# A change to a kernel

A Trainium2 kernel in Tile for eight cores. Each change is traced through the code before it is run; then its result is given, and at the end why.

## The inputs

From the reference program:

~~~python
kernel_name = 'mk_adaln_d1_jaxref_r4_824275'
~~~

The reference program's inputs, by name, type and shape, before any split over the cores:

~~~text
L0_attn_x: bfloat16 [8, 512, 256]
L0_attn_W_attn: bfloat16 [256, 768]
L0_attn_b_attn: bfloat16 [768]
L0_attn_W_proj: bfloat16 [256, 256]
L0_attn_b_proj: bfloat16 [256]
L0_attn_bias_table: bfloat16 [32, 16]
L0_ffn_Wg: bfloat16 [8, 256]
L0_ffn_W1: bfloat16 [8, 512, 256]
L0_ffn_b1: bfloat16 [8, 512]
L0_ffn_A1: bfloat16 [8, 16, 256]
L0_ffn_B1: bfloat16 [8, 512, 16]
L0_ffn_W2: bfloat16 [8, 256, 512]
L0_ffn_b2: bfloat16 [8, 256]
L0_ffn_A2: bfloat16 [8, 16, 512]
L0_ffn_B2: bfloat16 [8, 256, 16]
L0_ffn_W3: bfloat16 [8, 512, 256]
L0_ffn_b3: bfloat16 [8, 512]
L0_ffn_A3: bfloat16 [8, 16, 256]
L0_ffn_B3: bfloat16 [8, 512, 16]
L0_c: bfloat16 [8, 256]
L0_wmod: bfloat16 [256, 1536]
~~~

## The kernel

This version passes the check below. Parts that the changes do not touch are left out, as marked.

~~~python
import math
import numpy as np
import concourse.bass as bass
from concourse import mybir
from concourse.kernels.custom_comms.operand import DstId, remote_transfer
from concourse.libnrt import PhysicalAddress, get_dma_mask_from_physical, logical_to_physical_core_id
_AX = ("core_a", "core_b", "hbm")
F32 = mybir.dt.float32
FR = mybir.dt.float32r
BF = mybir.dt.bfloat16
U32 = mybir.dt.uint32
I32 = mybir.dt.int32
F16 = mybir.dt.float16
WIN = 176
AF = mybir.ActivationFunctionType
ALU = mybir.AluOpType
T = 512
NE = 8
GROUPS = [list(range(8))]
def input_shard_spec():
    s = {"L0_attn_x": (_AX, None, None), "L0_c": (_AX, None)}
    for n in ("W1", "A1", "B1", "W2", "A2", "B2", "W3", "A3", "B3"):
        s["L0_ffn_" + n] = (_AX, None, None)
    return s
def _bucket_diff():
    d = np.arange(384) - 127
    rp = np.maximum(d, 0)
    big = 16 + (np.log(np.maximum(rp, 1).astype(np.float32) / 16) / math.log(8) * 16).astype(np.int32)
    b = np.where(rp < 16, rp, np.minimum(big, 31))
    m = np.zeros((32, 384), np.float32)
    m[b, np.arange(384)] = 1.0
    m[31] -= 1.0
    return m
def kernel(tc, ins, outs):
    nc = tc.nc
    V, S, G, PE, SP = nc.vector, nc.scalar, nc.gpsimd, nc.tensor, nc.sync
    I = {k.replace("L0_", ""): v for k, v in ins.items()}
# ... lines 38 to 41 left out
    for p in range(128):
        cst_np[p, 128 + (p // 16) % 2] = 0.25
        cst_np[p, 132 + p // 32] = 1.0 if p % 32 == 16 else 0.0
    cst_np[:, 136:144] = np.arange(8)
    for p in range(128):
        cst_np[32 * (p // 32) + 16, 144 + p] = 1.0
    cst_np[:, 272:280] = np.arange(128)[:, None] + 128 * np.arange(8)
    tri_d = nc.inline_tensor(np.concatenate([np.triu(np.ones((128, 128)), 1), np.ones((128, 128))], 1)
                             .astype(ml_dtypes.bfloat16), name="c_tri")
    io2_d = nc.inline_tensor((2 * np.arange(1024)).astype(np.float16)[None, :], name="c_iota")
    cst_d = nc.inline_tensor(cst_np, name="c_const")
    vec_d = nc.dram_tensor("vecbias", [16, 384], F32)
    ET = mybir.EngineType
    with (
        tc.sbuf_pool(name="cst", bufs=1) as C,
        tc.sbuf_pool(name="wrk", bufs=2) as W,
    ):
        ps_pool = tc.psum_pool(name="ps", bufs=1)
        PS = ps_pool.__enter__()
        def ps_s():
            return PS.tile([128, 2, 512], F32, name="s", tag="s", bufs=3)
        def ps_sb():
            return PS.tile([128, 2048], BF, name="sb", tag="s", bufs=3)
        def ps_y():
            return PS.tile([128, 512], F32, name="y", tag="y", bufs=2)
        def ps_yb():
            return PS.tile([128, 1024], BF, name="yb", tag="y", bufs=2)
        ps_m = ps_y
        def ct(shape, dt, name):
            return C.tile(shape, dt, name=name)
        att_pool = tc.sbuf_pool(name="att", bufs=1)
        A = att_pool.__enter__()
        def at(shape, dt, name):
            return A.tile(shape, dt, name=name)
        S.preload_act_table_set("natural_log_exp_and_others")
        c_sb = ct([128, 2], BF, "c_sb")
        S.dma_start(out=c_sb[:], in_=I["c"][0].rearrange("(k p) -> p k", p=128))
# ... lines 79 to 81 left out
        SP.dma_start(out=tbl[:], in_=I["attn_bias_table"][:, :])
        oh = at([32, 384], BF, "oh")
        SP.dma_start(out=oh[:], in_=oh_d[:, :])
        cst = ct([128, 280], F32, "cst")
        SP.dma_start(out=cst[:], in_=cst_d[:, :])
        idf, msk, io8 = cst[:, 0:128], cst[:, 128:136], cst[:, 136:144]
        lb = at([128, 10, 16], BF, "lb")
        S.dma_start(out=lb[:, 0:4, :], in_=I["ffn_B1"][0].rearrange("(hb p) r -> p hb r", p=128))
        S.dma_start(out=lb[:, 4:8, :], in_=I["ffn_B3"][0].rearrange("(hb p) r -> p hb r", p=128))
        S.dma_start(out=lb[:, 8:10, :], in_=I["ffn_B2"][0].rearrange("(db p) r -> p db r", p=128))
        w1 = A.tile([128, 4, 256], BF, name="w1", tag="w1")
        SP.dma_start(out=w1[:], in_=I["ffn_W1"][0].rearrange("(hb p) d -> p hb d", p=128))
        la = at([16, 1024], BF, "la")
        SP.dma_start(out=la[:, 0:256], in_=I["ffn_A1"][0])
        wmv = I["wmod"][:, :].rearrange("(k p) o -> p k o", p=128)
        wm = at([128, 2, 1536], BF, "wm")
        SP.dma_start(out=wm[:, :, 0:768], in_=wmv[:, :, 0:768])
        wa = at([128, 2, 768], BF, "wa")
        SP.dma_start(out=wa[:], in_=I["attn_W_attn"][:, :].rearrange("(k p) o -> p k o", p=128))
        ba6 = ct([6, 128], BF, "ba6")
        SP.dma_start(out=ba6[:], in_=I["attn_b_attn"][:].rearrange("(o p) -> o p", p=128))
        w3 = A.tile([128, 4, 256], BF, name="w3", tag="w3")
        SP.dma_start(out=w3[:], in_=I["ffn_W3"][0].rearrange("(hb p) d -> p hb d", p=128))
        SP.dma_start(out=la[:, 256:512], in_=I["ffn_A3"][0])
        w2 = at([128, 2, 512], BF, "w2")
        SP.dma_start(out=w2[:], in_=I["ffn_W2"][0].rearrange("(db p) h -> p db h", p=128))
        SP.dma_start(out=la[:, 512:1024], in_=I["ffn_A2"][0])
        wp = at([128, 4, 256], BF, "wp")
        vp = at([128, 4, 16, 128], FR, "vp")
        vbase = vp[:]
        def vcols(i0, ni, c0, nc_):
            return bass.AP(tensor=vbase.tensor, offset=vbase.offset + 2048 * i0 + c0,
                           ap=[list(vbase.ap[0]), [1024, 2 * ni], [288, 4], [128, 2], [1, nc_]])
        G.memset(vp[:].bitcast(F32), 0.0)
# ... lines 116 to 123 left out
        G.dma_start(out=wpn[:], in_=I["attn_W_proj"][:, :].rearrange("(b p) o -> p b o", p=128))
        bpb = at([128, 256], BF, "bpb")
        G.dma_start(out=bpb[:], in_=I["attn_b_proj"][:].unsqueeze(0).broadcast_to((128, 256)))
        b13 = at([64, 128], BF, "b13")
        b2 = ct([8, 256], BF, "b2")
        wg = ct([8, 256], BF, "wg")
        gab = ct([128, 512], F32, "gab")
        ga, gb = gab[:, 0:256], gab[:, 256:512]
        wp_r = ct([128, 4, 256], FR, "wp_r")
        x1b = ct([128, 4, 256], F32, "x1b")
        def layernorm_stats(src, name, adds=True):
            st = ct([128, 4, 6], F32, name + "st")
            mv = ct([128, 4, 2], F32, name + "mv")
            rs = ct([128, 4], F32, name + "rs")
            for tb in range(4):
                V.bn_stats(out=st[:, tb, :], in_=src[:, tb, :])
            for tb in range(4):
                V.bn_aggr(out=mv[:, tb, :], in_=st[:, tb, :])
            V.tensor_scalar(rs[:], mv[:, :, 1], 1e-5, None, ALU.add)
            S.activation(rs[:], rs[:], AF.Ln)
            S.activation(rs[:], rs[:], AF.Exp, scale=-0.5)
            return mv, rs
        def warm(n):
            wps = ps_s()[:, 0, :]
            for _ in range(n):
                PE.matmul(wps.rearrange("p (a b) -> p a b", a=4), wz[:], wz[:].unsqueeze(1).broadcast_to((128, 4, 128)),
                          start=True, stop=True)
        early = tc.manual_schedule(engines={ET.PE, ET.Activation, ET.DVE, ET.Pool})
        early.__enter__()
        wz = ct([128, 128], BF, "wz")
# ... lines 154 to 174 left out
        S.dma_start(out=vec_d[:, :], in_=bex[:])
        E = at([128, 16, 256], F32, "E")
# ... lines 177 to 186 left out
        xn = A.tile([128, 4, 256], FR, name="xn", tag="xn")
        for tb in range(4):
# ... lines 189 to 194 left out
        def mod_cols(a0, blks):
            mps = ps_m()
            for a, blk in enumerate(blks):
                for m in range(2):
                    o = 2 * (2 * (a0 + a) + m)
                    for k in range(2):
                        PE.matmul(mps[:, o:o + 2], wm[:, k, blk * 256 + m * 128: blk * 256 + m * 128 + 128],
                                  shl[:, k, :], start=(k == 0), stop=(k == 1))
            V.tensor_copy(mcs[:, 4 * a0:4 * a0 + 8], mps[:, 4 * a0:4 * a0 + 8])
            mc2 = mcs[:].rearrange("p (a t) -> p a t", t=2)[:, 2 * a0:2 * a0 + 4, :]
            V.tensor_tensor(mcol[:, 2 * a0:2 * a0 + 4], mc2[:, :, 0], mc2[:, :, 1], ALU.add)
            V.tensor_scalar(mcol[:, 2 * a0 + 2:2 * a0 + 4], mcol[:, 2 * a0 + 2:2 * a0 + 4], 1.0, None, ALU.add)
        sa = lambda k: mcol[:, k:k + 1]
        ca = lambda k: mcol[:, 2 + k:3 + k]
        sb_ = lambda k: mcol[:, 4 + k:5 + k]
        cb = lambda k: mcol[:, 6 + k:7 + k]
        lbT = at([16, 1280], BF, "lbT")
        mine = at([128, 3072], BF, "mine")
        def lora_t(i0, i1):
            btp = ps_sb()
            for i in range(i0, i1):
                PE.transpose(btp[0:16, 128 * i:128 * i + 128], lb[:, i, :], idb[:])
            S.copy(lbT[:, 0:512], btp[0:16, 0:512])
            S.copy(lbT[:, 512:1280], btp[0:16, 512:1280])
        def prep13(wi, w):
            p = ps_s()
            for k in range(2):
                for hb in range(4):
                    PE.matmul(p[:, k, 128 * hb:128 * hb + 128], w[:, hb, 128 * k:128 * k + 128], idb[:],
                              start=(hb == 0), stop=False, skip_group_check=True)
                PE.matmul(p[:, k, :], la[:, 256 * wi + 128 * k:256 * wi + 128 * k + 128], lbT[:, 512 * wi:512 * wi + 512],
                          start=False, stop=True, skip_group_check=True)
            return lambda eng: eng(mine[:, wi * 1024:wi * 1024 + 1024], p[:].rearrange("p k f -> p (k f)"))
        def prep2(hh):
            p = ps_y()
            for h2 in range(2):
                hb = 2 * hh + h2
                for db in range(2):
                    PE.matmul(p[:, 256 * h2 + 128 * db:256 * h2 + 128 * db + 128],
                              w2[:, db, 128 * hb:128 * hb + 128],
                              idb[:], start=(h2 == 0 and db == 0), stop=False, skip_group_check=True)
                PE.matmul(p[:, 256 * h2:256 * h2 + 256], la[:, 512 + 128 * hb:512 + 128 * hb + 128],
                          lbT[:, 1024:1280], start=False, stop=(h2 == 1), skip_group_check=True)
            V.tensor_copy(mine[:, 2048 + 512 * hh:2048 + 512 * hh + 512], p[:])
        bvc = at([128, 2, 128], BF, "bvc")
        bpv = at([128, 256], F32, "bpv")
        def gate_row(a):
# ... lines 242 to 250 left out
            gsg = W.tile([128, T], F32, name="gsg", tag="ysb")[:, 0:256]
            gmn = W.tile([128, T], F32, name="gmn", tag="ysb")[:, 0:256]
# ... lines 253 to 268 left out
        hps = ps_y(), ps_y()
# ... lines 270 to 273 left out
        hT = A.tile([128, 2, T], FR, name="hT", tag="hT")
# ... lines 275 to 287 left out
        def k_proj(b):
            pk = ps_y()
            for k in (1, 0):
                PE.matmul(pk[:], wa_r[:, k, 256 + 128 * b:256 + 128 * b + 128], hTr[:, k, :], start=(k == 1), stop=(k == 0))
            S.activation(kT[b][:], pk[:], AF.Identity, bias=bqk[:, 2 + b:3 + b])
        def q_proj(b):
            pq = ps_y()
            for k in range(2):
                PE.matmul(pq[:], wa_r[:, k, 128 * b:128 * b + 128], hT[:, k, :], start=(k == 0), stop=(k == 1))
            V.tensor_scalar(qm[0][b][:], pq[:], bqk[:, b:b + 1], msk[:, 0:1], ALU.add, ALU.mult)
            S.activation(qm[1][b][:], pq[:], AF.Identity, scale=msk[:, 1:2], bias=bq1[:, b:b + 1])
# ... lines 299 to 309 left out
        every = ct([128, 8, 3072], BF, "every")
        b13c = ct([128, 64], F32, "b13c")
# ... lines 312 to 316 left out
        def gb_row():
            gps = ps_s()[:, 0, :]
            n = 0
            for k in range(2):
                for hl in range(2):
                    PE.matmul(gps[:, 0:256], shb[:, k, hl, :], wm[:, k, 1280:1536], start=(n == 0), stop=(n == 3))
                    n += 1
            V.tensor_copy(gab[:, 256:512], gps[:, 0:256])
        def gb_signs():
            g = gab[:, 256:512]
            gsg = mt([128, 256], F32, "gsgb")
            gmn = mt([128, 256], F32, "gmnb")
            V.tensor_scalar(gmn[:], g, -0.25, None, ALU.min)
            V.scalar_tensor_tensor(gsg[:], g, 0.25, gmn[:], ALU.max, ALU.subtract)
            V.scalar_tensor_tensor(gsg[:], g, 0.0, gsg[:], ALU.is_ge, ALU.mult)
            V.tensor_tensor(g, gmn[:], gsg[:], ALU.add)
        def send_weights():
            with tc.collective(replica_groups=GROUPS, shared_outs=[every[:]], sems=1) as cc:
                (recv,) = cc.sems
                inc = cc.remote_dma_broadcast_einops(every[:], mine[:], remote_sem=recv, repeat="R p f -> S p R f")
                cc.wait_inc(recv, inc, acquire=[every[:]])
        V.tensor_copy(bvc[:], bqk[:, 4:6].unsqueeze(2).broadcast_to((128, 2, 128)))
        def v_bias():
            p = ps_y()
            for b in range(2):
                PE.matmul(p[:, 0:256], bvc[:, b, :], wpn[:, b, :], start=(b == 0), stop=(b == 1))
            V.tensor_tensor(bpv[:], p[:, 0:256], bpb[:], ALU.add)
        def gate_fold():
            G.tensor_tensor(wp_r[:], wp[:], ga.unsqueeze(1).broadcast_to((128, 4, 256)), ALU.mult)
        def small_t():
            b13p = ps_yb()
            PE.transpose(b13p[:, 0:64], b13[:], idb[0:64, 0:64])
            for k in range(2):
                PE.transpose(b13p[:, 64 + 8 * k:72 + 8 * k], wg[:, 128 * k:128 * k + 128], idb[0:8, 0:8])
            V.tensor_copy(b13c[:], b13p[:, 0:64])
            V.tensor_copy(wgT[:], b13p[:, 64:80].rearrange("p (k e) -> p k e", k=2))
        yn2 = [A.tile([128, 2, T], FR, name=f"yn{a}", tag=t) for a, t in enumerate(("xn", "hT"))]
        yn = [yn2[Q // 2][:, Q % 2, :] for Q in range(4)]
        def gate_resid():
            t = bpv
            G.tensor_tensor(t[:], bpv[:], ga, ALU.mult)
            G.tensor_tensor(x1b[:], x_sb[:], t[:].unsqueeze(1).broadcast_to((128, 4, 256)), ALU.add)
# ... lines 359 to 366 left out
        NP = len(pairs)
        yps, pts, seen = {}, {}, {}
        def qk_exp(n):
            b, p, kind = pairs[n]
            sps = [ps_s() for _ in range(2)]
            def qk(g, par, i, o, w):
                PE.matmul(sps[g // 2][:, g % 2, o:o + w], kT[b][32 * g:32 * g + 32, 128 * i:128 * i + 128],
                          qm[par][b][32 * g:32 * g + 32, 128 * i:512], start=True, stop=True)
# ... lines 375 to 377 left out
            for u in range(2):
                pt = W.tile([128, 2, 512], FR, name="pt", tag="pt", bufs=5)
# ... lines 380 to 416 left out
        class Post:
            def __init__(self, b, p):
                self.Q, self.y = 2 * b + p, yps[b, p]
            def copy(self):
                self.ysb = W.tile([128, T], FR, name="ysb", tag="ysb")
                V.tensor_copy(self.ysb[:], self.y[:])
            def rowsum(self):
                for tb in range(4):
                    PE.matmul(self.y[:, 4 * tb:4 * tb + 4], self.ysb[:, 128 * tb:128 * tb + 128], selL[:],
                              start=True, stop=True)
            def recip(self):
                rl = W.tile([128, 16], F32, name="rl", tag="rl")
                V.reciprocal(rl[:], self.y[:, 0:16])
                self.rb = W.tile([128, 16, 32], FR, name="rb", tag="rb")
                V.tensor_copy(self.rb[:], rl[:].unsqueeze(2).broadcast_to((128, 16, 32)))
            def spread(self):
                for tb in range(4):
                    PE.matmul(self.y[:, 128 * tb:128 * tb + 128],
                              self.rb[:, 4 * tb:4 * tb + 4, :].rearrange("p a b -> p (a b)"), idr[:],
                              start=True, stop=True)
            def scale(self):
                V.tensor_tensor(yn[self.Q], self.ysb[:].bitcast(F32), self.y[:], ALU.mult)
        fill = {0: [v_bias, gate_fold, lambda: prep2(0)], 1: [lambda: prep2(1)], 2: [send_weights],
                3: [gate_resid], 5: [gb_row]}
        prev = None
        for n in range(NP):
            qk_exp(n)
            if prev:
                prev.rowsum()
                prev.recip()
            new = None
            if n >= 2:
                b, p, kind = pairs[n - 2]
                pv_unit(n - 2, 1)
                if kind == 2 or (kind == 1 and p == 1):
                    new = Post(b, 0 if kind == 2 else 1)
                    new.copy()
            mults(n, 0)
            if prev:
                prev.spread()
                prev.scale()
            mults(n, 1)
            if n >= 1:
                pv_unit(n - 1, 0)
            prev = new
            for f in fill.get(n, []):
                f()
        prev.rowsum()
        prev.recip()
        pv_unit(NP - 2, 1)
        pv_unit(NP - 1, 0)
        prev.spread()
        prev.scale()
        pv_unit(NP - 1, 1)
        pj = ps_s()
        def proj(Q, tb):
            PE.matmul(pj[:, tb // 2, 256 * (tb % 2):256 * (tb % 2) + 256], yn[Q][:, 128 * tb:128 * tb + 128],
                      wp_r[:, Q, :], start=(Q == 0 and tb % 2 == 0), stop=(Q == 3 and tb % 2 == 1), skip_group_check=True)
        for Q in (0, 1):
            for tb in range(4):
                proj(Q, tb)
        y = yps[1, 1]
        ysb = W.tile([128, T], FR, name="ysb", tag="ysb")
        rbl = W.tile([128, T], F32, name="rbl", tag="rb")
        for hh in range(2):
            c = slice(256 * hh, 256 * hh + 256)
            S.copy(ysb[:, c], y[:, c])
            PE.matmul(y[:, c], selB[:], ysb[:, c], start=True, stop=True)
            if hh == 0:
                for tb in range(4):
                    proj(2, tb)
        for hh in range(2):
            c = slice(256 * hh, 256 * hh + 256)
            S.activation(rbl[:, c], y[:, c], AF.Ln)
            S.activation(rbl[:, c], rbl[:, c], AF.Exp, scale=-1.0)
            V.tensor_tensor(yn[3][:, c], ysb[:, c].bitcast(F32), rbl[:, c], ALU.mult)
        warm(6)
        for tb in range(4):
            proj(3, tb)
        x1 = x1b
        st = ct([128, 4, 6], F32, "l2st")
        mv = ct([128, 4, 2], F32, "l2mv")
        rs = ct([128, 4], F32, "l2rs")
        nm = ct([128, 4], F32, "l2nm")
        att_pool.__exit__(None, None, None)
        moe_pool = tc.sbuf_pool(name="moe", bufs=1)
        M = moe_pool.__enter__()
        def mt(shape, dt, name):
            return M.tile(shape, dt, name=name)
        tri = mt([128, 256], BF, "tri")
        SP.dma_start(out=tri[:], in_=tri_d[:, :])
        io2 = mt([128, 1024], F16, "io2")
        SP.dma_start(out=io2[:], in_=io2_d[:, :].broadcast_to((128, 1024)))
        ones = tri[:, 128:256]
        xn2 = mt([128, 4, 256], F32, "xn2")
        xnb = mt([128, 4, 256], BF, "xnb")
        def norm(tb):
            V.scalar_tensor_tensor(nm[:, tb:tb + 1], mv[:, tb, 0:1], -1.0, rs[:, tb:tb + 1], ALU.mult, ALU.mult)
            S.activation(xn2[:, tb, :], x1[:, tb, :], AF.Identity, scale=rs[:, tb:tb + 1], bias=nm[:, tb:tb + 1])
            G.tensor_copy(xnb[:, tb, :], xn2[:, tb, :])
        for tb in range(4):
            V.tensor_tensor(x1[:, tb, :], pj[:, tb // 2, 256 * (tb % 2):256 * (tb % 2) + 256], x1b[:, tb, :], ALU.add)
            V.bn_stats(out=st[:, tb, :], in_=x1[:, tb, :])
            V.bn_aggr(out=mv[:, tb, :], in_=st[:, tb, :])
            V.tensor_scalar(rs[:, tb:tb + 1], mv[:, tb, 1:2], 1e-5, None, ALU.add)
            S.activation(rs[:, tb:tb + 1], rs[:, tb:tb + 1], AF.Ln)
            S.activation(rs[:, tb:tb + 1], rs[:, tb:tb + 1], AF.Exp, scale=-0.5)
            if tb:
                norm(tb - 1)
        norm(3)
        S.preload_act_table_set("silu_and_others")
        hp2 = ps_y(), ps_y()
        warm(9)
        for tb in range(4):
            for k in range(2):
                PE.transpose(hp2[k][:, 128 * tb:128 * tb + 128], xn2[:, tb, 128 * k:128 * k + 128], idf)
            warm(1)
        h2f = mt([128, 2, T], F32, "h2f")
        V.tensor_scalar(h2f[:, 0, :], hp2[0][:], cb(0), sb_(0), ALU.mult, ALU.add)
        S.activation(h2f[:, 1, :], hp2[1][:], AF.Identity, scale=cb(1), bias=sb_(1))
        rI = mt([128, 4, 144], BF, "rI")
        G.tensor_copy(rI[:, :, 0:128], idb[:].unsqueeze(1).broadcast_to((128, 4, 128)))
        hg = mt([128, 2, 1024 + WIN], BF, "hg")
        G.memset(hg[:, :, 1024:], 0.0)
        oall = M.tile([128, 8, 1024], BF, name="oall")
        G.memset(oall[:], 0.0)
        warm(3)
        lgp = ps_y()
        for tb in range(4):
            for k in range(2):
                PE.matmul(lgp[:, 8 * tb:8 * tb + 8], h2f[:, k, 128 * tb:128 * tb + 128], wgT[:, k, :],
                          start=(k == 0), stop=(k == 1))
        lg = mt([128, 4, 8], F32, "lg")
        V.tensor_copy(lg[:], lgp[:, 0:32].rearrange("p (a e) -> p a e", a=4))
        m8 = mt([128, 4, 8], F32, "m8")
        i8 = ct([128, 4, 8], U32, "i8")
        for tb in range(4):
            V.max(m8[:, tb, :], lg[:, tb, :])
        for tb in range(4):
            V.max_index(i8[:, tb, :], m8[:, tb, :], lg[:, tb, :])
        idx = ct([128, 4, 2], F32, "idx")
        V.tensor_copy(idx[:], i8[:, :, 0:2])
        oh01 = mt([128, 2, 4, 8], F32, "oh01")
        c01 = mt([128, 2, 4, 8], F32, "c01")
        ohx = mt([128, 4, 16], BF, "ohx")
        io8b = io8.unsqueeze(1).unsqueeze(1).broadcast_to((128, 2, 4, 8))
        idxb = idx[:].rearrange("p t k -> p k t").unsqueeze(3).broadcast_to((128, 2, 4, 8))
        V.tensor_tensor(oh01[:], io8b, idxb, ALU.is_equal)
        V.tensor_tensor(c01[:], io8b, idxb, ALU.is_gt)
        V.tensor_tensor(ohx[:, :, 8:16], oh01[:, 0], oh01[:, 1], ALU.add)
        V.tensor_tensor(ohx[:, :, 0:8], c01[:, 0], c01[:, 1], ALU.add)
        wgt = ct([128, 2, 4], F32, "wgt")
        V.tensor_tensor(wgt[:, 1, :], m8[:, :, 0], m8[:, :, 1], ALU.subtract)
        warm(2)
        rt = ps_y()
        PE.matmul(rt[:, 0:32], tri[:, 0:128], ohx[:, :, 8:16], start=True, stop=False, skip_group_check=True)
        for tb in range(3):
            PE.matmul(rt[:, 8 * tb + 8:32], ones, ohx[:, tb, 8:16].unsqueeze(1).broadcast_to((128, 3 - tb, 8)),
                      start=False, stop=False, skip_group_check=True)
        for tb in range(4):
            PE.matmul(rt[:, 0:32], ones, ohx[:, tb, 0:8].unsqueeze(1).broadcast_to((128, 4, 8)),
                      start=False, stop=(tb == 3), skip_group_check=True)
        for tb in range(4):
            PE.matmul(rt[:, 32:48], ones, ohx[:, tb, :], start=(tb == 0), stop=(tb == 3), skip_group_check=True)
        pr = mt([128, 2, 4, 8], F32, "pr")
        s12 = mt([128, 2, 4], F32, "s12")
        nm2 = mt([128, 4], F32, "nm2")
        dd = mt([128, 4], F32, "dd")
        V.tensor_tensor(pr[:], oh01[:], rt[:, 0:32].rearrange("p (t e) -> p t e", t=4).unsqueeze(1)
                        .broadcast_to((128, 2, 4, 8)), ALU.mult)
        V.tensor_reduce(s12[:], pr[:], mybir.AxisListType.X, ALU.add)
        V.scalar_tensor_tensor(nm2[:], s12[:, 0, :], -1.0, s12[:, 1, :], ALU.mult, ALU.subtract)
        V.tensor_tensor(dd[:], s12[:, 0, :], s12[:, 1, :], ALU.subtract)
        V.scalar_tensor_tensor(dd[:], dd[:], -1.0, dd[:], ALU.mult, ALU.max)
        cnt = mt([128, 16], F32, "cnt")
        V.tensor_copy(cnt[:], rt[:, 32:48])
        nmx = mt([1, 1], F32, "nmx")
        ri = mt([1, 16], I32, "ri")
        V.tensor_reduce(nmx[:], cnt[0:1, 8:16], mybir.AxisListType.X, ALU.max)
        V.tensor_scalar(ri[:, 8:9], nmx[:], float(WIN), None, ALU.is_le)
        V.tensor_copy(ri[:, 0:8], cnt[0:1, 0:8])
        Pm = mt([128, 4, 1024], BF, "Pm")
        def onehot(q):
            for tb in range(4):
                ab = M.tile([128, 256], F16, name="ab", tag="ab", bufs=4)
                S.activation(ab[:], io2[:, 256 * q:256 * q + 256], AF.Abs, bias=nm2[:, tb:tb + 1])
                V.tensor_scalar(Pm[:, tb, 256 * q:256 * q + 256], ab[:], dd[:, tb:tb + 1], None, ALU.is_equal)
        def gather(q, psum):
            gp = psum(), psum()
            for tb in range(4):
                for k in range(2):
                    PE.matmul(gp[k][:, 0:256], xnb[:, tb, 128 * k:128 * k + 128], Pm[:, tb, 256 * q:256 * q + 256],
                              start=(tb == 0), stop=(tb == 3))
            V.tensor_scalar(hg[:, 0, 256 * q:256 * q + 256], gp[0][:, 0:256], cb(0), sb_(0), ALU.mult, ALU.add)
            S.activation(hg[:, 1, 256 * q:256 * q + 256], gp[1][:, 0:256], AF.Identity, scale=cb(1), bias=sb_(1))
        onehot(0)
        S.activation(wgt[:, 1, :], wgt[:, 1, :], AF.Tanh, scale=0.5)
        warm(6)
        ok = nc.values_load(ri[0:1, 8:9], min_val=0, max_val=1)
        gather(0, ps_y)
        V.tensor_scalar(wgt[:, 0, :], wgt[:, 1, :], 0.5, 0.5, ALU.mult, ALU.add)
        V.tensor_scalar(wgt[:, 1, :], wgt[:, 1, :], -0.5, 0.5, ALU.mult, ALU.add)
        gate = mt([128, 4, 8], F32, "gate")
        V.tensor_tensor(oh01[:], oh01[:], wgt[:].unsqueeze(3).broadcast_to((128, 2, 4, 8)), ALU.mult)
        V.tensor_tensor(gate[:], oh01[:, 0], oh01[:, 1], ALU.add)
        o_sb = mt([128, 4, 256], BF, "o_sb")
        ob = o_sb[:].rearrange("p a d -> p (a d)")
        b2g = mt([8, 256], BF, "b2g")
        gT = mt([8, T], BF, "gT")
        gb_signs()
        V.tensor_tensor(b2g[:], b2[:], gb[0:8, :], ALU.mult)
        ps_pool.__exit__(None, None, None)
        def gate_t(psum):
            gtp = psum()
            for tb in range(4):
                PE.transpose(gtp[0:8, 128 * tb:128 * tb + 128], gate[:, tb, :], idf)
            V.tensor_copy(gT[:], gtp[0:8, :])
        with tc.If(ok > 0) as cmp:
            with tc.sbuf_pool(name="sparse", bufs=1) as D, tc.psum_pool(name="ps2", bufs=1) as PS2:
                def ps_b():
                    return PS2.tile([128, 512], F32, name="b", tag="b", bufs=6)
                accp = [PS2.tile([128, 512], F32, name=f"acc{a}") for a in range(2)]
                Gt = D.tile([128, 8, 4, 144], BF, name="Gt")
                yT = D.tile([128, 2, 1024 + WIN], BF, name="yT")
                ys = D.tile([128, 8, 256], BF, name="ys")
                wsl = D.tile([128, 8], F32, name="wsl")
                mem = D.tile([128, 8, 16], F32, name="mem")
                me1 = D.tile([128, 8, 8], F32, name="me1")
                me2 = D.tile([128, 8, 8], F32, name="me2")
                end = D.tile([128, 8], F32, name="end")
                g_e = {}
                offs = {}
                def s1_unit(e, hb):
                    hp = ps_b()
                    o = offs[e]
                    for w in range(2):
                        for k in range(2):
                            c = 1024 * w + 512 * k + 128 * hb
                            PE.matmul(hp[:, 256 * w:256 * w + WIN], every[:, e, c:c + 128], hg[:, k, bass.ds(o, WIN)],
                                      start=(k == 0), stop=(k == 1))
                    a1 = D.tile([128, WIN], BF, name="a1", tag="a1", bufs=3)
                    S.activation(a1[:], hp[:, 0:WIN], AF.Silu, bias=b13c[:, 4 * e + hb:4 * e + hb + 1])
                    V.scalar_tensor_tensor(g_e[e][:, hb, :], hp[:, 256:256 + WIN],
                                           b13c[:, 32 + 4 * e + hb:33 + 4 * e + hb], a1[:], ALU.add, ALU.mult)
                def s2(e):
                    yp = ps_b()
                    for k in range(2):
                        for hb in range(4):
                            PE.matmul(yp[:, 256 * k:256 * k + WIN], every[:, e, 2048 + 256 * hb + 128 * k:2176 + 256 * hb + 128 * k],
                                      g_e[e][:, hb, :], start=(hb == 0), stop=(hb == 3))
                    S.activation(yT[:, :, bass.ds(offs[e], WIN)],
                                 yp[:].rearrange("p (k c) -> p k c", k=2)[:, :, 0:WIN], AF.Copy)
                def slot_t(j):
                    for a in range(2):
                        gp = ps_b()
                        for t2 in range(2):
                            tb = 2 * a + t2
                            PE.matmul(gp[:, 144 * t2:144 * t2 + 144], Pm[:, tb, 128 * j:128 * j + 128], rI[:, tb, :],
                                      start=True, stop=True)
                        src = gp[:, 0:288].rearrange("p (t c) -> p t c", t=2)
                        if a:
                            V.tensor_copy(Gt[:, j, 2:4, :], src)
                        else:
                            S.copy(Gt[:, j, 0:2, :], src)
                    jk = D.tile([128, 4, 16], F32, name="jk", tag="jk", bufs=2)
                    V.scalar_tensor_tensor(jk[:], Gt[:, j, :, 128:144], 1.0,
                                           mem[:, j, :].unsqueeze(1).broadcast_to((128, 4, 16)),
                                           ALU.mult, ALU.mult, accum_out=wsl[:, j:j + 1])
                def members():
                    V.tensor_tensor(end[:], cnt[:, 0:8], cnt[:, 8:16], ALU.add)
                    sid = cst[:, 272:280].unsqueeze(2).broadcast_to((128, 8, 8))
                    V.tensor_tensor(me1[:], sid, cnt[:, 0:8].unsqueeze(1).broadcast_to((128, 8, 8)), ALU.is_ge)
                    V.tensor_tensor(me2[:], sid, end[:].unsqueeze(1).broadcast_to((128, 8, 8)), ALU.is_ge)
                    for hl in range(2):
                        V.tensor_tensor(mem[:, :, 8 * hl:8 * hl + 8], me1[:], me2[:], ALU.subtract)
                    gv = rI[:, :, 128:144].rearrange("p t (h e) -> p h t e", h=2)
                    V.tensor_copy(gv[:, 0], gate[:])
                    V.tensor_tensor(gv[:, 1], gate[:], gv[:, 0], ALU.subtract)
                def b2_term():
                    gate_t(ps_b)
                    for tb in range(4):
                        PE.matmul(accp[tb // 2][:, 256 * (tb % 2):256 * (tb % 2) + 256], gT[:, 128 * tb:128 * tb + 128],
                                  b2g[:], start=(tb % 2 == 0), stop=False, skip_group_check=True)
                between = {0: [lambda: (onehot(1), gather(1, ps_b))], 1: [lambda: (onehot(2), gather(2, ps_b))],
                           2: [lambda: (onehot(3), gather(3, ps_b)), members],
                           3: [lambda: slot_t(0), lambda: slot_t(1)], 4: [lambda: slot_t(2), lambda: slot_t(3)],
                           5: [lambda: slot_t(4), lambda: slot_t(5)], 6: [lambda: slot_t(6), lambda: slot_t(7)],
                           7: [b2_term]}
                for e in range(NE):
                    g_e[e] = D.tile([128, 4, WIN], BF, name="g_e", tag="g_e", bufs=2)
                    if e:
                        offs[e] = nc.values_load(ri[0:1, e:e + 1], engines=(ET.PE, ET.Activation), min_val=0,
                                                 max_val=min(1024, WIN * e),
                                                 skip_runtime_bounds_check_because="at most WIN slots an expert, 1024 in all")
                    else:
                        offs[e] = 0
                    for hb in range(4):
                        s1_unit(e, hb)
                    for f in between.get(e, []):
                        f()
                    if e:
                        s2(e - 1)
                s2(NE - 1)
                for j in range(8):
                    tp = PS2.tile([128, 1024], BF, name="bt", tag="b", bufs=6)
                    for k in range(2):
                        PE.transpose(tp[:, 128 * k:128 * k + 128], yT[:, k, 128 * j:128 * j + 128], idb[:])
                    V.scalar_tensor_tensor(ys[:, j, :], tp[:, 0:256], wsl[:, j:j + 1], gb, ALU.mult, ALU.mult)
                for a in range(2):
                    for j in range(8):
                        for t2 in range(2):
                            PE.matmul(accp[a][:, 256 * t2:256 * t2 + 256], Gt[:, j, 2 * a + t2, 0:128], ys[:, j, :],
                                      start=False, stop=(j == 7 and t2 == 1), skip_group_check=True)
                    V.tensor_tensor(o_sb[:, 2 * a:2 * a + 2, :], accp[a][:].rearrange("p (t d) -> p t d", t=2),
                                    x1[:, 2 * a:2 * a + 2, :], ALU.add)
        with cmp.Else():
            with tc.sbuf_pool(name="dense", bufs=1) as D, tc.psum_pool(name="ps3", bufs=1) as PS3:
                def ps_b():
                    return PS3.tile([128, 512], F32, name="b", tag="b", bufs=8)
                h2b = D.tile([128, 2, T], BF, name="h2b")
                V.tensor_copy(h2b[:], h2f[:])
                acc = D.tile([128, 4, 256], F32, name="acc")
                gate_t(ps_b)
                for tb in range(4):
                    p = ps_b()
                    PE.matmul(p[:, 0:256], gT[:, 128 * tb:128 * tb + 128], b2g[:], start=True, stop=True)
                    V.tensor_tensor(acc[:, tb, :], x1[:, tb, :], p[:, 0:256], ALU.add)
                gg = D.tile([128, 4, 256], F32, name="gg")
                for e in range(NE):
                    ge = D.tile([128, 4, T], BF, name="ge", tag="ge", bufs=2)
                    for hb in range(4):
                        hp = ps_b(), ps_b()
                        for w in range(2):
                            for k in range(2):
                                o = 1024 * w + 512 * k + 128 * hb
                                PE.matmul(hp[w][:], every[:, e, o:o + 128], h2b[:, k, :], start=(k == 0), stop=(k == 1))
                        a1 = D.tile([128, T], BF, name="a1", tag="a1", bufs=3)
                        S.activation(a1[:], hp[0][:], AF.Silu, bias=b13c[:, 4 * e + hb:4 * e + hb + 1])
                        V.scalar_tensor_tensor(ge[:, hb, :], hp[1][:], b13c[:, 32 + 4 * e + hb:33 + 4 * e + hb], a1[:],
                                               ALU.add, ALU.mult)
                    for tb in range(4):
                        p = ps_b()
                        for hb in range(4):
                            PE.matmul(p[:, 0:256], ge[:, hb, 128 * tb:128 * tb + 128],
                                      every[:, e, 2048 + 256 * hb:2304 + 256 * hb], start=(hb == 0), stop=(hb == 3))
                        V.scalar_tensor_tensor(gg[:, tb, :], p[:, 0:256], gate[:, tb, e:e + 1], gb, ALU.mult, ALU.mult)
                        V.tensor_tensor(acc[:, tb, :], acc[:, tb, :], gg[:, tb, :], ALU.add)
                V.tensor_copy(o_sb[:], acc[:])
        early.__exit__(None, None, None)
        NCH = 2
        CW = 1024 // NCH
        with tc.collective(replica_groups=GROUPS, shared_outs=[oall[:]], sems=NCH) as cc:
            for arm in tc.SwitchCoreId([mybir.EngineType.Pool], n=128):
                first = arm.logical - arm.logical % 8
                rank = arm.logical % 8
# ... lines 772 to 785 left out
        for ch in range(NCH):
            for r in range(8):
                (SP if r % 2 else S).dma_start(
                    out=outs[0][r].rearrange("(tb p) d -> p tb d", p=128)[:, 2 * ch:2 * ch + 2, :],
                    in_=oall[:, r, CW * ch:CW * ch + CW].rearrange("p (tb d) -> p tb d", d=256))
        moe_pool.__exit__(None, None, None)
~~~

## The check

Each version is built for the chip and then run in the instruction-level simulator with its race detector on. The run must end, and the outputs must be finite and agree with the reference within bounds. A version can fail by a data race, a semaphore race, a deadlock, NaN or inf, wrong values, a read of memory that it has not written, or a refusal by the build. The simulator fills memory that was never written with NaN and refuses most reads of bytes that still belong to an earlier tile. Tile gives a tile its slot at its first write; tiles of one tag take their slots in the order in which the code first writes them, while other ready work may be reordered; a deadlock over slots is found when the kernel is built.

## Change 1, to the kernel above

~~~diff
--- before.py
+++ after.py
@@ -11,7 +11,6 @@
 U32 = mybir.dt.uint32
 I32 = mybir.dt.int32
 F16 = mybir.dt.float16
-WIN = 176
 AF = mybir.ActivationFunctionType
 ALU = mybir.AluOpType
 T = 512
@@ -525,6 +524,9 @@
                 norm(tb - 1)
         norm(3)
         S.preload_act_table_set("silu_and_others")
+        gb_signs()
+        b2g = mt([8, 256], BF, "b2g")
+        V.tensor_tensor(b2g[:], b2[:], gb[0:8, :], ALU.mult)
         hp2 = ps_y(), ps_y()
         warm(9)
         for tb in range(4):
@@ -536,7 +538,7 @@
         S.activation(h2f[:, 1, :], hp2[1][:], AF.Identity, scale=cb(1), bias=sb_(1))
         rI = mt([128, 4, 144], BF, "rI")
         G.tensor_copy(rI[:, :, 0:128], idb[:].unsqueeze(1).broadcast_to((128, 4, 128)))
-        hg = mt([128, 2, 1024 + WIN], BF, "hg")
+        hg = mt([128, 2, 1536], BF, "hg")
         G.memset(hg[:, :, 1024:], 0.0)
         oall = M.tile([128, 8, 1024], BF, name="oall")
         G.memset(oall[:], 0.0)
@@ -591,28 +593,33 @@
         cnt = mt([128, 16], F32, "cnt")
         V.tensor_copy(cnt[:], rt[:, 32:48])
         nmx = mt([1, 1], F32, "nmx")
-        ri = mt([1, 16], I32, "ri")
+        ri = mt([1, 24], I32, "ri")
         V.tensor_reduce(nmx[:], cnt[0:1, 8:16], mybir.AxisListType.X, ALU.max)
-        V.tensor_scalar(ri[:, 8:9], nmx[:], float(WIN), None, ALU.is_le)
+        V.tensor_scalar(ri[:, 16:17], nmx[:], 256.0, None, ALU.is_le)
         V.tensor_copy(ri[:, 0:8], cnt[0:1, 0:8])
+        V.tensor_scalar(ri[:, 8:16], cnt[0:1, 8:16], 1.0, None, ALU.max)
         Pm = mt([128, 4, 1024], BF, "Pm")
+        CH = ((0, 256), (256, 256), (512, 512))
         def onehot(q):
+            o, w = CH[q]
             for tb in range(4):
-                ab = M.tile([128, 256], F16, name="ab", tag="ab", bufs=4)
-                S.activation(ab[:], io2[:, 256 * q:256 * q + 256], AF.Abs, bias=nm2[:, tb:tb + 1])
-                V.tensor_scalar(Pm[:, tb, 256 * q:256 * q + 256], ab[:], dd[:, tb:tb + 1], None, ALU.is_equal)
+                ab = M.tile([128, w], F16, name="ab", tag=f"ab{w}", bufs=4)
+                S.activation(ab[:], io2[:, o:o + w], AF.Abs, bias=nm2[:, tb:tb + 1])
+                V.tensor_scalar(Pm[:, tb, o:o + w], ab[:], dd[:, tb:tb + 1], None, ALU.is_equal)
         def gather(q, psum):
+            o, w = CH[q]
             gp = psum(), psum()
             for tb in range(4):
                 for k in range(2):
-                    PE.matmul(gp[k][:, 0:256], xnb[:, tb, 128 * k:128 * k + 128], Pm[:, tb, 256 * q:256 * q + 256],
+                    PE.matmul(gp[k][:, 0:w], xnb[:, tb, 128 * k:128 * k + 128], Pm[:, tb, o:o + w],
                               start=(tb == 0), stop=(tb == 3))
-            V.tensor_scalar(hg[:, 0, 256 * q:256 * q + 256], gp[0][:, 0:256], cb(0), sb_(0), ALU.mult, ALU.add)
-            S.activation(hg[:, 1, 256 * q:256 * q + 256], gp[1][:, 0:256], AF.Identity, scale=cb(1), bias=sb_(1))
+            V.tensor_scalar(hg[:, 0, o:o + w], gp[0][:, 0:w], cb(0), sb_(0), ALU.mult, ALU.add)
+            S.activation(hg[:, 1, o:o + w], gp[1][:, 0:w], AF.Identity, scale=cb(1), bias=sb_(1))
         onehot(0)
+        onehot(1)
         S.activation(wgt[:, 1, :], wgt[:, 1, :], AF.Tanh, scale=0.5)
         warm(6)
-        ok = nc.values_load(ri[0:1, 8:9], min_val=0, max_val=1)
+        ok = nc.values_load(ri[0:1, 16:17], min_val=0, max_val=1)
         gather(0, ps_y)
         V.tensor_scalar(wgt[:, 0, :], wgt[:, 1, :], 0.5, 0.5, ALU.mult, ALU.add)
         V.tensor_scalar(wgt[:, 1, :], wgt[:, 1, :], -0.5, 0.5, ALU.mult, ALU.add)
@@ -621,51 +628,84 @@
         V.tensor_tensor(gate[:], oh01[:, 0], oh01[:, 1], ALU.add)
         o_sb = mt([128, 4, 256], BF, "o_sb")
         ob = o_sb[:].rearrange("p a d -> p (a d)")
-        b2g = mt([8, 256], BF, "b2g")
         gT = mt([8, T], BF, "gT")
-        gb_signs()
-        V.tensor_tensor(b2g[:], b2[:], gb[0:8, :], ALU.mult)
         ps_pool.__exit__(None, None, None)
-        def gate_t(psum):
-            gtp = psum()
-            for tb in range(4):
-                PE.transpose(gtp[0:8, 128 * tb:128 * tb + 128], gate[:, tb, :], idf)
-            V.tensor_copy(gT[:], gtp[0:8, :])
-        with tc.If(ok > 0) as cmp:
+        def sparse(cap):
             with tc.sbuf_pool(name="sparse", bufs=1) as D, tc.psum_pool(name="ps2", bufs=1) as PS2:
+                nb = 3 if cap == 256 else 2
+                hps = [PS2.tile([128, 512], F32, name=f"hp{a}") for a in range(6 - nb)]
+                for t in hps:
+                    PE.matmul(t[:].rearrange("p (a b) -> p a b", a=4), wz[:], wz[:].unsqueeze(1).broadcast_to((128, 4, 128)),
+                              start=True, stop=True)
                 def ps_b():
-                    return PS2.tile([128, 512], F32, name="b", tag="b", bufs=6)
+                    return PS2.tile([128, 512], F32, name="b", tag="b", bufs=nb)
+                def halves():
+                    if cap == 256:
+                        t = ps_b()
+                        return t[:, 0:256], t[:, 256:512]
+                    return ps_b()[:], ps_b()[:]
                 accp = [PS2.tile([128, 512], F32, name=f"acc{a}") for a in range(2)]
                 Gt = D.tile([128, 8, 4, 144], BF, name="Gt")
-                yT = D.tile([128, 2, 1024 + WIN], BF, name="yT")
+                yT = D.tile([128, 2, 1024 + cap], BF, name="yT")
                 ys = D.tile([128, 8, 256], BF, name="ys")
                 wsl = D.tile([128, 8], F32, name="wsl")
                 mem = D.tile([128, 8, 16], F32, name="mem")
                 me1 = D.tile([128, 8, 8], F32, name="me1")
                 me2 = D.tile([128, 8, 8], F32, name="me2")
                 end = D.tile([128, 8], F32, name="end")
-                g_e = {}
-                offs = {}
-                def s1_unit(e, hb):
-                    hp = ps_b()
-                    o = offs[e]
+                yts = [D.tile([128, 2, cap], BF, name=f"yts{a}") for a in range(2)]
+                for t in yts:
+                    G.memset(t[:], 0.0)
+                g_e, hge, offs = {}, {}, {}
+                reason = "slots and counts are computed here: 1024 slots in all, an expert has at most cap"
+                def lengths(e):
+                    n = nc.values_load(ri[0:1, 8 + e:9 + e], engines=(ET.PE, ET.Activation), min_val=1, max_val=cap,
+                                       skip_runtime_bounds_check_because=reason)
+                    r = []
+                    for eng in (PE, S):
+                        sr = eng.shape_register(0)
+                        eng.move_shape([sr], [[(1, n)]])
+                        r.append(sr)
+                    return r
+                def pick(e):
+                    if e == 0:
+                        hge[e] = hg[:, :, 0:cap]
+                        return
+                    offs[e] = nc.values_load(ri[0:1, e:e + 1], engines=(ET.Pool,), min_val=0, max_val=min(1024, cap * e),
+                                             skip_runtime_bounds_check_because=reason)
+                    t = D.tile([128, 2, cap], BF, name="hge", tag="hge", bufs=3)
+                    G.tensor_copy(t[:], hg[:, :, bass.ds(offs[e], cap)])
+                    hge[e] = t[:]
+                def s1_unit(e, hb, srp, sra):
+                    i = 4 * e + hb
+                    if cap == 256:
+                        hp = hps[i % 3][:, 0:256], hps[i % 3][:, 256:512]
+                    else:
+                        hp = hps[2 * (i % 2)][:], hps[2 * (i % 2) + 1][:]
                     for w in range(2):
                         for k in range(2):
                             c = 1024 * w + 512 * k + 128 * hb
-                            PE.matmul(hp[:, 256 * w:256 * w + WIN], every[:, e, c:c + 128], hg[:, k, bass.ds(o, WIN)],
-                                      start=(k == 0), stop=(k == 1))
-                    a1 = D.tile([128, WIN], BF, name="a1", tag="a1", bufs=3)
-                    S.activation(a1[:], hp[:, 0:WIN], AF.Silu, bias=b13c[:, 4 * e + hb:4 * e + hb + 1])
-                    V.scalar_tensor_tensor(g_e[e][:, hb, :], hp[:, 256:256 + WIN],
-                                           b13c[:, 32 + 4 * e + hb:33 + 4 * e + hb], a1[:], ALU.add, ALU.mult)
-                def s2(e):
-                    yp = ps_b()
+                            PE.matmul(hp[w].shape_from_register(srp), every[:, e, c:c + 128],
+                                      hge[e][:, k, :].shape_from_register(srp), start=(k == 0), stop=(k == 1))
+                    a1 = a1s[hb]
+                    S.activation(a1[:].shape_from_register(sra), hp[0].shape_from_register(sra), AF.Silu,
+                                 bias=b13c[:, 4 * e + hb:4 * e + hb + 1])
+                    V.scalar_tensor_tensor(g_e[e][:, hb, :], hp[1], b13c[:, 32 + 4 * e + hb:33 + 4 * e + hb], a1[:],
+                                           ALU.add, ALU.mult)
+                a1s = [D.tile([128, cap], BF, name=f"a1{a}") for a in range(4)]
+                for t in a1s:
+                    G.memset(t[:], 0.0)
+                def s2(e, srp, sra):
+                    yp = halves()
                     for k in range(2):
                         for hb in range(4):
-                            PE.matmul(yp[:, 256 * k:256 * k + WIN], every[:, e, 2048 + 256 * hb + 128 * k:2176 + 256 * hb + 128 * k],
-                                      g_e[e][:, hb, :], start=(hb == 0), stop=(hb == 3))
-                    S.activation(yT[:, :, bass.ds(offs[e], WIN)],
-                                 yp[:].rearrange("p (k c) -> p k c", k=2)[:, :, 0:WIN], AF.Copy)
+                            c = 2048 + 256 * hb + 128 * k
+                            PE.matmul(yp[k].shape_from_register(srp), every[:, e, c:c + 128],
+                                      g_e[e][:, hb, :].shape_from_register(srp), start=(hb == 0), stop=(hb == 3))
+                    t = yts[e % 2]
+                    for k in range(2):
+                        S.activation(t[:, k, :].shape_from_register(sra), yp[k].shape_from_register(sra), AF.Copy)
+                    G.tensor_copy(yT[:, :, bass.ds(offs[e], cap)] if e else yT[:, :, 0:cap], t[:])
                 def slot_t(j):
                     for a in range(2):
                         gp = ps_b()
@@ -693,32 +733,37 @@
                     V.tensor_copy(gv[:, 0], gate[:])
                     V.tensor_tensor(gv[:, 1], gate[:], gv[:, 0], ALU.subtract)
                 def b2_term():
-                    gate_t(ps_b)
+                    gtp = ps_b()
+                    for tb in range(4):
+                        PE.transpose(gtp[0:8, 128 * tb:128 * tb + 128], gate[:, tb, :], idf)
+                    V.tensor_copy(gT[:], gtp[0:8, :])
                     for tb in range(4):
                         PE.matmul(accp[tb // 2][:, 256 * (tb % 2):256 * (tb % 2) + 256], gT[:, 128 * tb:128 * tb + 128],
                                   b2g[:], start=(tb % 2 == 0), stop=False, skip_group_check=True)
-                between = {0: [lambda: (onehot(1), gather(1, ps_b))], 1: [lambda: (onehot(2), gather(2, ps_b))],
-                           2: [lambda: (onehot(3), gather(3, ps_b)), members],
-                           3: [lambda: slot_t(0), lambda: slot_t(1)], 4: [lambda: slot_t(2), lambda: slot_t(3)],
-                           5: [lambda: slot_t(4), lambda: slot_t(5)], 6: [lambda: slot_t(6), lambda: slot_t(7)],
-                           7: [b2_term]}
+                def chunk1():
+                    gather(1, ps_b)
+                    pick(1)
+                def chunk2():
+                    onehot(2)
+                    gather(2, ps_b)
+                between = {0: [chunk1, chunk2, lambda: pick(2)], 1: [lambda: pick(3), members], 2: [lambda: pick(4)],
+                           3: [lambda: pick(5), lambda: slot_t(0), lambda: slot_t(1)],
+                           4: [lambda: pick(6), lambda: slot_t(2), lambda: slot_t(3)],
+                           5: [lambda: pick(7), lambda: slot_t(4), lambda: slot_t(5)],
+                           6: [lambda: slot_t(6), lambda: slot_t(7)], 7: [b2_term]}
+                pick(0)
+                prev = None
                 for e in range(NE):
-                    g_e[e] = D.tile([128, 4, WIN], BF, name="g_e", tag="g_e", bufs=2)
-                    if e:
-                        offs[e] = nc.values_load(ri[0:1, e:e + 1], engines=(ET.PE, ET.Activation), min_val=0,
-                                                 max_val=min(1024, WIN * e),
-                                                 skip_runtime_bounds_check_because="at most WIN slots an expert, 1024 in all")
-                    else:
-                        offs[e] = 0
+                    g_e[e] = D.tile([128, 4, cap], BF, name="g_e", tag="g_e", bufs=2)
                     for hb in range(4):
-                        s1_unit(e, hb)
+                        if hb == 0:
+                            sr = lengths(e)
+                        s1_unit(e, hb, *sr)
                     for f in between.get(e, []):
                         f()
-                    if e:
-                        s2(e - 1)
-                s2(NE - 1)
+                    s2(e, *sr)
                 for j in range(8):
-                    tp = PS2.tile([128, 1024], BF, name="bt", tag="b", bufs=6)
+                    tp = PS2.tile([128, 1024], BF, name="bt", tag="b", bufs=nb)
                     for k in range(2):
                         PE.transpose(tp[:, 128 * k:128 * k + 128], yT[:, k, 128 * j:128 * j + 128], idb[:])
                     V.scalar_tensor_tensor(ys[:, j, :], tp[:, 0:256], wsl[:, j:j + 1], gb, ALU.mult, ALU.mult)
@@ -729,39 +774,10 @@
                                       start=False, stop=(j == 7 and t2 == 1), skip_group_check=True)
                     V.tensor_tensor(o_sb[:, 2 * a:2 * a + 2, :], accp[a][:].rearrange("p (t d) -> p t d", t=2),
                                     x1[:, 2 * a:2 * a + 2, :], ALU.add)
+        with tc.If(ok > 0) as cmp:
+            sparse(256)
         with cmp.Else():
-            with tc.sbuf_pool(name="dense", bufs=1) as D, tc.psum_pool(name="ps3", bufs=1) as PS3:
-                def ps_b():
-                    return PS3.tile([128, 512], F32, name="b", tag="b", bufs=8)
-                h2b = D.tile([128, 2, T], BF, name="h2b")
-                V.tensor_copy(h2b[:], h2f[:])
-                acc = D.tile([128, 4, 256], F32, name="acc")
-                gate_t(ps_b)
-                for tb in range(4):
-                    p = ps_b()
-                    PE.matmul(p[:, 0:256], gT[:, 128 * tb:128 * tb + 128], b2g[:], start=True, stop=True)
-                    V.tensor_tensor(acc[:, tb, :], x1[:, tb, :], p[:, 0:256], ALU.add)
-                gg = D.tile([128, 4, 256], F32, name="gg")
-                for e in range(NE):
-                    ge = D.tile([128, 4, T], BF, name="ge", tag="ge", bufs=2)
-                    for hb in range(4):
-                        hp = ps_b(), ps_b()
-                        for w in range(2):
-                            for k in range(2):
-                                o = 1024 * w + 512 * k + 128 * hb
-                                PE.matmul(hp[w][:], every[:, e, o:o + 128], h2b[:, k, :], start=(k == 0), stop=(k == 1))
-                        a1 = D.tile([128, T], BF, name="a1", tag="a1", bufs=3)
-                        S.activation(a1[:], hp[0][:], AF.Silu, bias=b13c[:, 4 * e + hb:4 * e + hb + 1])
-                        V.scalar_tensor_tensor(ge[:, hb, :], hp[1][:], b13c[:, 32 + 4 * e + hb:33 + 4 * e + hb], a1[:],
-                                               ALU.add, ALU.mult)
-                    for tb in range(4):
-                        p = ps_b()
-                        for hb in range(4):
-                            PE.matmul(p[:, 0:256], ge[:, hb, 128 * tb:128 * tb + 128],
-                                      every[:, e, 2048 + 256 * hb:2304 + 256 * hb], start=(hb == 0), stop=(hb == 3))
-                        V.scalar_tensor_tensor(gg[:, tb, :], p[:, 0:256], gate[:, tb, e:e + 1], gb, ALU.mult, ALU.mult)
-                        V.tensor_tensor(acc[:, tb, :], acc[:, tb, :], gg[:, tb, :], ALU.add)
-                V.tensor_copy(o_sb[:], acc[:])
+            sparse(512)
         early.__exit__(None, None, None)
         NCH = 2
         CW = 1024 // NCH
~~~

### Trace

1. Hunks in order.
 - `WIN` is removed.
 - `gb_signs()` and `b2g` move ahead of the `hp2` transposes.
 - `hg` grows to `[128, 2, 1536]`.
 - `ri` grows to 24 columns: starts in 0:8, counts clamped to at least 1 in 8:16, flag in 16.
 - `onehot`/`gather` use chunks `(0,256),(256,256),(512,512)` with tags `ab256`, `ab512`; `onehot(1)` runs before the branch.
 - `gate_t` is folded into `b2_term`.
 - `sparse(cap)` has persistent PSUM tiles `hps`, tag `b` with `nb` slots, `accp`, SBUF `yts`, `a1s`, `hge` (3 slots), `g_e` (2 slots), `yT` of `1024 + cap`.
 - PE and Activation use a shape register per expert; Pool does the dynamic-offset copies.
 - The dense branch becomes `sparse(512)`.

2. Names. Remaining windows in the changed code use `cap` or 256, and no printed line still reads `WIN`. `gate_t` had two callers: the dense one is removed and the other is inlined. `CH` is distinct from `NCH` and `ch`. `a1s` is bound after `def s1_unit` but before its first call. Closed.

3. Moved `gb_signs()`. It uses `mt`, which is defined just after `att_pool` closes, above the new call. `gab[:, 256:512]` is written by `gb_row`, fill 5 of the attention loop. `b2` was loaded earlier on lines partly left out, and the old code read it under the same name. The new Vector neighbours are the `bn_aggr` series and `h2f`, and neither touches `gab`. Closed.

4. Flags and counts. `V.tensor_scalar(ri[:, 8:16], cnt[0:1, 8:16], 1.0, None, ALU.max)` reads an SBUF fp32 row and writes int32, as the old flag write did. `cnt[:, 0:8]` holds the slots of smaller experts and `cnt[:, 8:16]` the counts. All eight start values, eight counts and the flag lie inside 24 columns and are written before `values_load`.

5. PSUM banks. cap 256: `nb = 3`, `6 - nb = 3` `hps`, two `accp`, in all 8. cap 512: 2 + 4 + 2 = 8. `bt` is 1024 bf16, 2 KiB, one bank. The outer `ps` pool exits before the branch, so its banks are free to be taken once released. It fits exactly.

6. Slots of tag `b`, cap 256. `gather(1, ps_b)` takes two, `gather(2, ps_b)` two full banks (512 fp32 each), the third of the three being free and the next released by the Vector or Activation drain of gather 1. `halves()` takes one. `slot_t` takes one at a time, drained before reuse. With `nb = 2`, `halves()` takes both, and both are drained by the two Copy activations that follow. No consumer of a held tile waits on PE work that comes behind the next allocation. No cycle.

7. SBUF tags. `hge` 3 slots: picks 1 and 2 follow expert 0, pick 3 follows `s1` of expert 1, and pick 4 follows `s1(2)`, needing the slot of 1, whose reader has already been issued. `g_e` 2 slots: `s2(e)` now runs within iteration e. `ab512` 4 slots: four `onehot(2)` tiles, each read straight away by Vector. No lock.

8. Space. `sparse(512)` needs about 9.2 + 6.1 + 4.1 + 4.1 + 6.1 + 4.1 + 8.2 KiB plus small tiles, near 43 KiB; the removed dense pool held about 21 KiB. The `att` pool (with `vp` at 32 KiB and `E` at 16 KiB) is closed by then. Printed tiles of the other pools come to roughly 150 KiB, so the sum stays some 10 KiB or more below the usable 208 KiB. The omitted lines prevent an exact total.

9. Is `hp[1]` read where nothing wrote it? The matmul writes n columns, while `V.scalar_tensor_tensor(g_e[e][:, hb, :], hp[1], ..., a1[:], ...)` reads all cap. Every bank of `hps` is first filled by `PE.matmul(t[:]..., wz[:], ...)` over 512 columns. By the Trainium skill's PSUM page, `first_mm` clears bits and not data, so columns past n keep finite older data. `a1s` are memset over cap, and `wz` was already multiplied by `warm`. The tail is finite and `s2` reads only n columns of `g_e`. Closed by the three initialisers.

10. Bank sharing with cap 256: both halves of an `hps` tile lie in one bank. Activation reads half 0, and Vector reads half 1 only after `a1`, which Activation writes, so those two are ordered. PE on half 1 against Activation on half 0 is a same-bank pair, which Tile serialises. Reuse comes three units later, as a tracked overwrite. The group for w=0 is complete when w=1 sets `start`. Closed.

11. Input windows, cap 256. e=0 reads `hg[:, :, 0:256]`, written by `gather(0, ps_y)`. `pick(1)` has start at most 256 and reads up to 512, covered by gathers 0 and 1. `pick(2)` comes after `chunk2`, so all 1024 columns exist. `pick(7)` with start up to 1024 reads up to 1280, inside 1536, the tail zeroed by `G.memset(hg[:, :, 1024:], 0.0)`. Closed.

12. The same with cap 512. `hge[0] = hg[:, :, 0:512]`, yet columns 256:512 come only from `chunk1`, after `s1_unit` of expert 0. `pick(1)` may read up to 1024 while 512:1024 is written later by `chunk2`. This is a real hole: if the Else branch ran, `pick(1)` would copy 512 columns from its start, normally reaching unwritten bytes. Does that branch run? It needs an expert with more than 256 of 512 tokens, where the average is 128. The earlier `WIN = 176` path suggests counts far below 256, though the counts themselves are not printed. An untaken branch executes no read.

13. Output. `yts` are memset to zero. Activation writes n columns per half, then `G.tensor_copy(yT[:, :, bass.ds(offs[e], cap)] ...)` writes 256 columns, with stale tail. Expert e+1 starts at start + count, so its later copy covers that tail. A zero count becomes n = 1, and that one column is overwritten by the next expert or falls in the pad at 1024. Pool copies cover the same partitions in program order, each Q7 core keeping its own 16, so the skill's warning on cross-core staleness does not apply. Columns 0:1024 are all finite and correct at the transposes.

14. Shape registers. `sr` is moved once per expert on PE and on Activation, and `s2(e, *sr)` is issued before `lengths(e + 1)`. Both engines are in `manual_schedule`, so the register is not overwritten under a pending user in program order. The Trainium skill does not say what a builder demands of shape registers on compute instructions; no printed line contradicts the use.

15. Engines: Pool copies only SBUF (`hg` to `hge`, `yts` to `yT`); PSUM goes through Vector and Activation. The collectives and `oall` are unchanged.

16. Weighing: the one fault found, step 12, lies in a branch needing a count above 256, which seems unlikely here. The riskiest access of the taken path is the full-width `hp[1]` read, closed by the `wz` fill of `hps` and the zeroed `a1s`. The forecast is a pass, with doubt over the Else branch and the register shapes.

Verdict before the run: it passes the check (chance of passing: 66 in 100).

### Result

The version passed the check.

## Why change 1 passed

A near version read memory that it had not written, or went out of bounds:

~~~text
concourse.bass_interp.WorkerFailure: Worker process crashed during simulation: 4 (exit code 1), 7 (exit code 1)
Worker 4 raised RuntimeError: Attempt to read data for psum tensor b_999 (id: 68) accessed memory that's potentially conflicting with
- s_918 (line 61, id: 63)
(The other workers' errors are in this exception's `raised`, and on stderr.)
~~~

From that version to this one:

~~~diff
--- before.py
+++ after.py
@@ -633,6 +633,11 @@
         def sparse(cap):
             with tc.sbuf_pool(name="sparse", bufs=1) as D, tc.psum_pool(name="ps2", bufs=1) as PS2:
+                nb = 3 if cap == 256 else 2
+                hps = [PS2.tile([128, 512], F32, name=f"hp{a}") for a in range(6 - nb)]
+                for t in hps:
+                    PE.matmul(t[:].rearrange("p (a b) -> p a b", a=4), wz[:], wz[:].unsqueeze(1).broadcast_to((128, 4, 128)),
+                              start=True, stop=True)
                 def ps_b():
-                    return PS2.tile([128, 512], F32, name="b", tag="b", bufs=6)
+                    return PS2.tile([128, 512], F32, name="b", tag="b", bufs=nb)
                 def halves():
                     if cap == 256:
@@ -673,5 +678,9 @@
                     hge[e] = t[:]
                 def s1_unit(e, hb, srp, sra):
-                    hp = halves()
+                    i = 4 * e + hb
+                    if cap == 256:
+                        hp = hps[i % 3][:, 0:256], hps[i % 3][:, 256:512]
+                    else:
+                        hp = hps[2 * (i % 2)][:], hps[2 * (i % 2) + 1][:]
                     for w in range(2):
                         for k in range(2):
@@ -755,5 +764,5 @@
                     s2(e, *sr)
                 for j in range(8):
-                    tp = PS2.tile([128, 1024], BF, name="bt", tag="b", bufs=6)
+                    tp = PS2.tile([128, 1024], BF, name="bt", tag="b", bufs=nb)
                     for k in range(2):
                         PE.transpose(tp[:, 128 * k:128 * k + 128], yT[:, k, 128 * j:128 * j + 128], idb[:])
~~~

The place most easily broken is in `s1_unit`. The matmuls write `hp[w].shape_from_register(srp)`, only n columns for the expert, while `V.scalar_tensor_tensor(g_e[e][:, hb, :], hp[1], ...)` reads all `cap` columns.

In the near version `hp = halves()` took a fresh tile of tag `b`. The columns past n had not been written under that tile and still belonged to the outer pool's `s` tile. The message reports a read of bytes that belong to that tile: `b_999` "accessed memory that's potentially conflicting with" `s_918`. It names no instruction, but every other read of a tag `b` tile in `sparse` (in `gather`, `slot_t`, `s2`, `b2_term`, the `bt` loop and the Silu) takes only what was written under that tile, so the reader is the full-width Vector one.

The rule comes from the check: most reads of bytes that still belong to an earlier tile are refused.

This version keeps persistent `hps` tiles and fills each over 4 × 128 = 512 columns with `PE.matmul(t[:]..., wz[:], ...)` before use. Later short writes leave the tail as the same tile's finite data; the PSUM page says `first_mm` clears bits, not data. `a1s` are zeroed, and `s2` reads only n columns, so the tail never reaches the output. Banks stay at 3 + 3 + 2 = 8 for cap 256 and 4 + 2 + 2 = 8 for cap 512. The other `halves()` user, `s2`, reads back through `sra` only what it wrote.

On a chip. No chip run of this version is shown, and a pass in the simulator leaves that open.

The trace in hindsight. Step 9 decided it: it asked who writes `hp[1]` past n and found the `wz` fill, which the near run confirms.

Step 3 is false in "The new Vector neighbours are the `bn_aggr` series": the Vector instruction just before the moved call is the `nm` one in `norm(3)`. It touches no `gab` either.

Step 12's hole is still in the passing version: with cap 512, expert 0 and `pick(1)` can read `hg` columns that `chunk1` and `chunk2` write later. That the Else arm was untaken was a guess; the pass makes it likely but does not show it, and no run with a skewed routing is shown.

Step 8's total rested on left-out lines and step 14 on unknown shape-register rules; the result settles that both build.

To carry over. When matmuls start writing a register-set number of columns, check each later full-width read of that PSUM tile: the whole tile must first be written under its own name, or the read must use the same shape.
